# A change to a kernel

A Trainium2 kernel in raw Bass. Each change is traced through the code before it is run; then its result is given, and at the end why.

## The inputs

From the reference program:

~~~python
kernel_name = 'mk_hybrid_d2_jaxref_r8_84f127'
~~~

The reference program's inputs, by name, type and shape:

~~~text
L0_attn_a_x: float32 [2, 1024, 128]
L0_attn_a_x_r: float32 [128]
L0_attn_a_x_w: float32 [128]
L0_attn_a_x_k: float32 [128]
L0_attn_a_x_v: float32 [128]
L0_attn_a_x_a: float32 [128]
L0_attn_a_x_b: float32 [128]
L0_attn_a_x_g: float32 [128]
L0_attn_a_W_r: float32 [128, 128]
L0_attn_a_W_w: float32 [128, 128]
L0_attn_a_W_k: float32 [128, 128]
L0_attn_a_W_v: float32 [128, 128]
L0_attn_a_W_a: float32 [128, 128]
L0_attn_a_W_b: float32 [128, 128]
L0_attn_a_W_g: float32 [128, 128]
L0_attn_a_W_o: float32 [128, 128]
L0_attn_a_b_o: float32 [128]
L0_attn_a_gn_w: float32 [128]
L0_attn_a_gn_b: float32 [128]
L0_attn_b_gamma1: float32 [128]
L0_attn_b_beta1: float32 [128]
L0_attn_b_wq: float32 [128, 16, 8]
L0_attn_b_wk: float32 [128, 16, 8]
L0_attn_b_wv: float32 [128, 16, 8]
L0_attn_b_wo: float32 [16, 8, 128]
L0_attn_b_w1: float32 [128, 512]
L0_attn_b_b1: float32 [512]
L0_attn_b_w2: float32 [512, 128]
L0_attn_b_b2: float32 [128]
L0_ffn_W_router: float32 [128, 4]
L0_ffn_W1: float32 [4, 128, 512]
L0_ffn_b1: float32 [4, 512]
L0_ffn_Wo: float32 [512, 128]
L0_ffn_bo: float32 [128]
L0_ffn_ln_gamma: float32 [128]
L0_ffn_ln_beta: float32 [128]
L1_attn_a_Wq: bfloat16 [1024, 128]
L1_attn_a_bq: bfloat16 [1024]
L1_attn_a_Wk: bfloat16 [1024, 128]
L1_attn_a_bk: bfloat16 [1024]
L1_attn_a_Wv: bfloat16 [1024, 128]
L1_attn_a_bv: bfloat16 [1024]
L1_attn_a_Wo: bfloat16 [128, 1024]
L1_attn_a_bo: bfloat16 [128]
L1_attn_b_in_proj_w: float32 [128, 544]
L1_attn_b_conv_k: float32 [4, 1, 544]
L1_attn_b_conv_b: float32 [544]
L1_attn_b_theta: float32 [1, 1, 32, 8, 1]
L1_attn_b_decay_slopes: float32 [28]
L1_attn_b_anchor_slopes: float32 [4]
L1_attn_b_score_scale: float32 [32]
L1_attn_b_deriv_logits: float32 [3]
L1_attn_b_W_re: float32 [8, 8]
L1_attn_b_W_im: float32 [8, 8]
L1_attn_b_norm_scale: float32 [16]
L1_attn_b_out_proj_w: float32 [256, 128]
L1_ffn_Wq: float32 [128, 2560]
L1_ffn_Wkv: float32 [128, 5120]
L1_ffn_Ws: float32 [128, 40]
L1_ffn_Wd: float32 [128, 40]
L1_ffn_Wo: float32 [64, 640]
~~~

## The kernel

This version passes the check below. Parts that the changes do not touch are left out, as marked.

~~~python
from contextlib import ExitStack, contextmanager
import concourse.bass as bass
import numpy as np
from concourse import mybir
F32 = mybir.dt.float32
BF16 = mybir.dt.bfloat16
ALU = mybir.AluOpType
ACT = mybir.ActivationFunctionType
AX = mybir.AxisListType
P = 128
BATCH = 2
SEQ = 1024
# ... lines 13 to 15 left out
CHUNKS = TOKENS // CHUNK
class Chain:
    def __init__(self, eng, sem):
        self.eng, self.sem, self.n, self.at = eng, sem, 0, 0
# ... lines 20 to 29 left out
    def loop(self, rounds, steps):
        before = self.n
# ... lines 32 to 34 left out
        assert self.n == before + steps, (self.n - before, steps)
        self.n = before + rounds * steps
        self.at = 0
class Core:
# ... lines 39 to 60 left out
    def row(self, ap, tiles=TILES):
        return ap.unsqueeze(1).to_broadcast([P, tiles, ap.shape[-1]])
    def col(self, ap, n=P):
        return ap.unsqueeze(2).to_broadcast([P, ap.shape[1], n])
def dve_norm(core, step, src, dst, square, stat, eps, var_ready, rstd_ready, turn):
    v = core.nc.vector
    step(v.tensor_reduce(stat[:, 0], src[:], AX.X, ALU.add))
    step(v.tensor_scalar(stat[:, 0], stat[:, 0], 1.0 / P, None, ALU.mult))
    step(v.tensor_tensor(dst[:], src[:], core.col(stat[:, 0]), ALU.subtract))
# ... lines 70 to 78 left out
def tile_moments(core, step, src, moments, stat, tiles, eps, var_ready):
    v = core.nc.vector
    for t in tiles:
        step.later(v.bn_stats(moments[:, t, 2:8], src[:, t, :]))
# ... lines 83 to 87 left out
    step(v.tensor_scalar(stat[:, 0, span], moments[:, span, 1], eps, None, ALU.add))
    v.reciprocal(stat[:, 0, span], stat[:, 0, span]).then_inc(var_ready, 1)
def act_tile_rstd(core, act, stat, tiles, var_ready, rstd_ready, turn):
    span = slice(tiles[0], tiles[-1] + 1)
    act.wait_ge(var_ready, turn)
    core.nc.scalar.activation(stat[:, 1, span], stat[:, 0, span], ACT.Sqrt).then_inc(rstd_ready, 1)
def pe_transpose_tiles(core, pe, src, ready, full, empty):
    pe.wait_ge(*ready)
    for g in range(CHUNKS):
        if g >= 2:
            pe.wait_ge(empty[0], empty[1] + g - 1)
        for t in range(4):
            ins = core.nc.tensor.transpose(core.ps[g % 2][:, t * P:(t + 1) * P], src[:, 4 * g + t, :],
                                           core.ident[:])
        ins.then_inc(full, 1)
def act_copy_transposed(core, act, dst, full, empty, turn=0):
    for g in range(CHUNKS):
        act.wait_ge(full, turn + g + 1)
        core.nc.scalar.copy(dst[:, g * CHUNK:(g + 1) * CHUNK], core.ps[g % 2][:]).then_inc(empty, 1)
def load_stage(core):
    nc = core.nc
    with ExitStack() as ctx:
        loaded = core.semaphore(ctx, "residual_in")
        block = core.block(ctx)
        @block.sync
        def _(sp):
            sp.dma_start(core.x[:], core.dram["x"].rearrange("b (t p) c -> p (b t) c", p=P)).then_inc(loaded, 16)
            sp.dma_start(core.ident[:], core.dram["identity"]).then_inc(loaded, 16)
            sp.wait_ge(loaded, 32)
def store_stage(core):
    nc = core.nc
    with nc.semaphore("result_out") as stored, nc.Block() as block:
        @block.sync
        def _(sp):
            sp.dma_start(core.dram["out"].rearrange("b (t p) c -> p (b t) c", p=P), core.x[:]).then_inc(stored, 16)
            sp.wait_ge(stored, 16)
def rwkv_stage(core):
    nc, d = core.nc, core.dram
    H, K = 16, 8
    STEPS = 64
    PER = SEQ // STEPS
    COLS = BATCH * PER
    ROWS = 2 * K
    BLOCK = 8
    PAD = STEPS + BLOCK
    SCAN = ("w", "k", "v", "a", "b", "r")
    ORDER = ("r", "w", "k", "v", "a", "b", "g")
    tag = "rw_"
    with ExitStack() as ctx:
        sb = lambda name, shape, dt=F32: ctx.enter_context(nc.sbuf_tensor(tag + name, shape, dt))
        sem = lambda name: core.semaphore(ctx, tag + name)
        weights = sb("weights", [P, 8, P])
        mix = sb("mix", [P, 7])
        bo, gn = sb("bo", [P, P]), sb("gn", [P, 2])
        head = sb("head", [P, H])
        same = sb("same", [P, P])
        pick = sb("pick", [P, K, P])
        give = sb("give", [P, K, P])
        pool2 = sb("pool2", [P, 2, 2 * H])
        spread2 = sb("spread2", [P, 2, P])
        eye = sb("eye", [P, K])
        seq = {n: sb(n, [P, COLS, PAD]) for n in SCAN}
        g_t = sb("g_t", [P, TOKENS])
        state = sb("state", [P, 2, COLS, ROWS])
        yr = sb("yr", [P, 2, ROWS, COLS, BLOCK])
        kv = sb("kv", [P, 2, K, COLS * BLOCK])
        ya, x1 = sb("ya", [P, 2, PER, ROWS]), sb("x1", [P, 2, PER, ROWS])
        o, yc = sb("o", [P, COLS, PAD]), sb("yc", [P, COLS, PAD])
        borders = sb("borders", [P, COLS, K])
        stat = sb("stat", [P, 4, TILES])
        inv = sb("inv", [P, CHUNK])
        flat_yr = yr[:].rearrange("p i r c s -> p (i r c s)")
        square = flat_yr[:, 0:2048].rearrange("p (t c) -> p t c", c=P)
        diff, mixed = flat_yr[:, 2048:4096], [flat_yr[:, 4096:6144], flat_yr[:, 6144:8192]]
        wide = flat_yr[:, 0:4096].rearrange("p (n c) -> p n c", c=P)
        tight = flat_yr[:, 4096:8192].rearrange("p (n c) -> p n c", c=P)
        loads = sem("loads")
        var_ready, rstd_ready, normed = sem("var_ready"), sem("rstd_ready"), sem("normed")
        xt_full, xt_copied = sem("xt_full"), sem("xt_copied")
        mixed_ready, proj_full, proj_ready = sem("mixed_ready"), sem("proj_full"), sem("proj_ready")
# ... lines 168 to 174 stand in the diff
        fix_ready, fix_full = sem("fix_ready"), sem("fix_full")
        gn_in, gn_full = sem("gn_in"), sem("gn_full")
        res_ready, res_full = sem("res_ready"), sem("res_full")
        dve_step, pool_step = sem("dve_step"), sem("pool_step")
        LOADS = 13
        banks0 = core.banks[:, 0:4, :].rearrange("p k n -> p (k n)")
        banks4 = core.banks[:, 4:8, :].rearrange("p k n -> p (k n)")
        cols = lambda t, off: t[:, :, off:off + STEPS]
        lot = lambda bank, i: core.ps[bank][:, 256 * i:256 * i + 256].rearrange("p (c r) -> p c r", r=ROWS)
        block = core.block(ctx)
        @block.sync
        def _(sp):
            pairs = ((weights[:], d["rw_w"].rearrange("k c n -> c k n")), (mix[:], d["rw_mix"]), (bo[:], d["rw_bo"].partition_broadcast(P)),
                     (gn[:], d["rw_gn"]), (head[:], d["head_mask"]), (same[:], d["rw_same"]), (pick[:], d["rw_pick"]),
                     (give[:], d["rw_give"]), (pool2[:], d["rw_pool2"]), (spread2[:], d["rw_spread2"]), (eye[:], d["rw_eye"]))
            for dst, src in pairs:
                sp.dma_start(dst, src).then_inc(loads, 16)
        @block.tensor
        def _(pe):
            mm = nc.tensor.matmul
            pe_transpose_tiles(core, pe, core.xn, (normed, 1), xt_full, (xt_copied, 0))
            pe.wait_ge(loads, 11 * 16)
            pe.wait_ge(xt_copied, CHUNKS)
            for i in range(7):
                pe.wait_ge(mixed_ready, i + 1)
                for c in range(CHUNKS):
                    if i >= 2:
                        pe.wait_ge(proj_ready, (i - 2) * CHUNKS + c + 1)
                    mm(core.ps[4 * (i % 2) + c], weights[:, i, :], mixed[i % 2][:, c * CHUNK:(c + 1) * CHUNK], start=True,
                       stop=True).then_inc(proj_full, 1)
            pe.wait_ge(proj_ready, 7 * CHUNKS)
            for i, n in enumerate("ab"):
                pe.wait_ge(sq_ready, i + 1)
                for c in range(CHUNKS):
                    ins = mm(core.ps[0][32 * c:32 * c + 32, :], pool2[:, i, :], mixed[i][:, c * CHUNK:(c + 1) * CHUNK],
                             start=(i == 0), stop=(i == 1), tile_position=(0, 32 * c), skip_group_check=True)
            ins.then_inc(sq_full, 1)
            pe.wait_ge(inv_ready, 1)
            for i in range(2):
                if i:
                    pe.wait_ge(unit_ready, 1)
                for c in range(CHUNKS):
                    ins = mm(core.ps[4 + c], spread2[32 * c:32 * c + 32, i, :], inv[32 * c:32 * c + 32, :], start=True, stop=True)
                ins.then_inc(inv_full, 1)
            pe.wait_ge(unit_ready, 2)
            def spread_v(q, s):
                r = s // 2
                ins = mm(core.ps[2 + r % 2][:, (s % 2) * 256:(s % 2 + 1) * 256], give[:, s, :], seq["v"][:, :, q * BLOCK:(q + 1) * BLOCK],
                         start=True, stop=True)
                if s % 2:
                    ins.then_inc(v_full, 1)
            def output(i, row):
                ins = mm(core.ps[4 + row // K][:, 0:256], pick[:, row % K, :], yr[:, i, row],
                         start=(row % K == 0), stop=(row % K == K - 1))
                if row % K == K - 1:
                    ins.then_inc(o_full, 1)
            for s in range(K):
                if s in (4, 6):
                    pe.wait_ge(kv_ready, s // 2 - 1)
                spread_v(0, s)
            pe.sem_inc(o_full, 4)
            for qq in range(STEPS // BLOCK // 2):
                for i in range(2):
                    q = qq * 2 + i
                    todo = list(range(ROWS))
                    for s in range(BLOCK):
                        n = q * BLOCK + s
                        for b in range(BATCH):
                            pe.wait_ge(y_ready, n * 2 + b + 1)
                            mm(core.ps[b][:, 0:256], same[:], ya[:, b].rearrange("p c r -> p (c r)"), start=True, stop=True).then_inc(u_full, 1)
                            if b == 0:
                                if s % 2 == 0:
                                    pe.wait_ge(kv_ready, q * 4 + s // 2 + 3)
                                spread_v(q + 1, s)
                            elif s:
                                if s == 1:
                                    pe.wait_ge(yr_ready, q * BLOCK + 1)
                                    pe.wait_ge(o_copied, q * 2 + 2)
                                for row in todo[:3 if s <= 2 else 2]:
                                    output(1 - i, row)
                                    todo.remove(row)
            pe.wait_ge(yr_ready, STEPS + 1)
            pe.wait_ge(o_copied, STEPS // BLOCK * 2 + 2)
            for row in range(ROWS):
                output(1, row)
            pe.wait_ge(wide_ready, 1)
            for m in range(COLS // 4):
                if m >= 2:
                    pe.wait_ge(wide_copied, m - 1)
                for t in range(4):
                    ins = nc.tensor.transpose(core.ps[m % 2][:, t * P:(t + 1) * P], wide[:, 4 * m + t, :], core.ident[:])
                ins.then_inc(wide_full, 1)
            pe.wait_ge(wide_copied, COLS // 4)
            for c in range(PER - 1):
                pe.wait_ge(border_ready, c + 1)
                for b in range(BATCH):
                    ins = mm(core.ps[2 + c % 2][:, b * K:(b + 1) * K], tight[:, b * PER + c, :], borders[:, b * PER + c, :],
                             start=True, stop=True)
                ins.then_inc(border_full, 1)
            pe.wait_ge(fix_ready, 1)
            pe.wait_ge(o_copied, STEPS // BLOCK * 2 + 4)
            for c in range(COLS):
                ins = mm(core.ps[4 + c // 8][:, (c % 8) * STEPS:(c % 8 + 1) * STEPS], wide[:, c, :], yc[:, c, BLOCK:BLOCK + STEPS],
                         start=True, stop=True)
            ins.then_inc(fix_full, 1)
            pe.wait_ge(gn_in, 1)
            for c in range(CHUNKS):
                ins = mm(core.ps[c], same[:], mixed[0][:, c * CHUNK:(c + 1) * CHUNK], start=True, stop=True)
            ins.then_inc(gn_full, 1)
            pe.wait_ge(gn_in, 2)
            for c in range(CHUNKS):
                ins = mm(core.ps[0][32 * c:32 * c + 32, :], pool2[:, 0, :], mixed[1][:, c * CHUNK:(c + 1) * CHUNK],
                         start=True, stop=True, tile_position=(0, 32 * c), skip_group_check=True)
            ins.then_inc(gn_full, 1)
            pe.wait_ge(inv_ready, 2)
            for c in range(CHUNKS):
                ins = mm(core.ps[4 + c], spread2[32 * c:32 * c + 32, 0, :], inv[32 * c:32 * c + 32, :], start=True, stop=True)
            ins.then_inc(gn_full, 1)
            pe.wait_ge(res_ready, 1)
            for t in range(TILES):
                ins = mm(core.ps[t // 4][:, (t % 4) * P:(t % 4 + 1) * P], mixed[0][:, t * P:(t + 1) * P], weights[:, 7, :],
                         start=True, stop=True)
            ins.then_inc(res_full, 1)
        @block.scalar
        def _(act):
            act_rstd(core, act, stat, var_ready, rstd_ready, 1)
            act_copy_transposed(core, act, core.xt, xt_full, xt_copied)
            func = {"w": (ACT.Sigmoid, -1.0), "k": (ACT.Tanh, 1.0), "g": (ACT.Sigmoid, 1.0)}
            for i, n in enumerate(ORDER):
                for c in range(CHUNKS):
                    act.wait_ge(proj_full, i * CHUNKS + c + 1)
                    src = core.ps[4 * (i % 2) + c]
                    if n == "g":
                        dst = g_t[:, c * CHUNK:(c + 1) * CHUNK]
                    else:
                        off = 1 if n == "r" else 0
                        dst = seq[n][:, 8 * c:8 * c + 8, off:off + STEPS]
                        src = src.rearrange("p (c s) -> p c s", s=STEPS)
                    f, scale = func.get(n, (ACT.Copy, 1.0))
                    nc.scalar.activation(dst, src, f, scale=scale).then_inc(proj_ready, 1)
            act.wait_ge(sq_full, 1)
            nc.scalar.activation(inv[:], core.ps[0], ACT.Sqrt).then_inc(len_ready, 1)
            act.sem_inc(o_copied, 2)
            act.wait_ge(y_ready, 2)
            act.sem_inc(x_copied, 2)
            def copy_outputs(q, i):
                act.wait_ge(o_full, q * 2 + i + 5)
                nc.scalar.copy((o, yc)[i][:, :, q * BLOCK:(q + 1) * BLOCK],
# ... lines 323 to 328 stand in the diff
                    for b in range(BATCH):
                        copy_state(q * BLOCK + s, s, b)
                    if s == 4:
                        copy_outputs(q, 0)
                copy_outputs(q, 1)
            for i in range(2):
                copy_outputs(STEPS // BLOCK, i)
            for m in range(COLS // 4):
                act.wait_ge(wide_full, m + 1)
                nc.scalar.copy(tight[:, 4 * m:4 * m + 4, :], core.ps[m % 2].rearrange("p (t c) -> p t c", c=P)).then_inc(wide_copied, 1)
            act.wait_ge(len_ready, 2)
            nc.scalar.activation(inv[:], inv[:], ACT.Sqrt).then_inc(inv_ready, 1)
        @block.gpsimd
        def _(pool):
            g = nc.gpsimd
            pool.wait_ge(inv_ready, 1)
            step = Chain(pool, pool_step)
            for qq in range(STEPS // BLOCK // 2):
                for i in range(2):
                    q = qq * 2 + i
                    pool.wait_ge(kv_ready, q * 4 + 4)
                    for s in range(BLOCK):
                        n = q * BLOCK + s
# ... lines 352 to 363 stand in the diff
            pool.wait_ge(x_copied, STEPS * 2 + 2)
            g.tensor_tensor(yr[:, 1, :, :, BLOCK - 1].rearrange("p r c -> p c r"), state[:, 1],
                            seq["r"][:, :, STEPS:STEPS + 1].to_broadcast([P, COLS, ROWS]), ALU.mult).then_inc(yr_ready, 1)
        @block.vector
        def _(dve):
            v = nc.vector
            step = Chain(dve, dve_step)
            step(dve_norm(core, step, core.x, core.xn, square, stat, 1e-5, var_ready, rstd_ready, 1))
            dve.sem_inc(normed, 1)
            dve.wait_ge(xt_copied, CHUNKS)
            dve.wait_ge(loads, 11 * 16)
            x_t = core.xt[:].rearrange("p (b s) -> p b s", b=BATCH)
            df = diff.rearrange("p (b s) -> p b s", b=BATCH)
            step(v.tensor_tensor(df[:, :, 1:SEQ], x_t[:, :, 0:SEQ - 1], x_t[:, :, 1:SEQ], ALU.subtract))
            step(v.tensor_scalar(df[:, :, 0:1], x_t[:, :, 0:1], -1.0, None, ALU.mult))
            for i in range(7):
                if i >= 2:
                    dve.wait_ge(proj_full, (i - 1) * CHUNKS)
                v.scalar_tensor_tensor(out=mixed[i % 2], in0=diff, scalar=mix[:, i:i + 1], in1=core.xt[:], op0=ALU.mult,
                                       op1=ALU.add).then_inc(mixed_ready, 1)
            for n in ("k", "v", "a"):
                step(v.memset(seq[n][:, :, STEPS:PAD], 0.0))
            step(v.memset(seq["r"][:, :, 0:1], 0.0))
            step(v.memset(state[:, 1, :, 0:K], 0.0))
            step(v.tensor_copy(state[:, 1, :, K:ROWS], eye[:].unsqueeze(1).to_broadcast([P, COLS, K])))
            dve.wait_ge(proj_ready, 7 * CHUNKS)
            for i, n in enumerate("ab"):
                step(v.tensor_tensor(mixed[i].rearrange("p (c s) -> p c s", s=STEPS), cols(seq[n], 0), cols(seq[n], 0), ALU.mult))
                dve.sem_inc(sq_ready, 1)
            dve.wait_ge(len_ready, 1)
            step(v.tensor_scalar(inv[:], inv[:], 1e-6, None, ALU.max))
            step(v.reciprocal(inv[:], inv[:]))
            dve.sem_inc(inv_ready, 1)
            for i, n in enumerate("ab"):
                dve.wait_ge(inv_full, i + 1)
                step(v.tensor_tensor(cols(seq[n], 0), cols(seq[n], 0), banks4.rearrange("p (c s) -> p c s", s=STEPS), ALU.mult))
                dve.sem_inc(unit_ready, 1)
            step(v.memset(yr[:, 1], 0.0))
            def key_values(q, r, i):
                v.tensor_tensor(kv[:, i, 2 * r:2 * r + 2].rearrange("p v (c s) -> p v c s", s=BLOCK),
                                core.ps[2 + r % 2].rearrange("p (v c s) -> p v c s", v=2, s=BLOCK),
                                seq["k"][:, :, q * BLOCK:(q + 1) * BLOCK].unsqueeze(1).to_broadcast([P, 2, COLS, BLOCK]),
                                ALU.mult).then_inc(kv_ready, 1)
            def times_a(n, b, src):
# ... lines 408 to 418 stand in the diff
                    for s in range(BLOCK):
                        n = q * BLOCK + s
                        for b in range(BATCH):
                            mine = slice(b * PER, (b + 1) * PER)
# ... lines 423 to 431 stand in the diff
            last = state[:, 1]
            dve.wait_ge(o_full, STEPS // BLOCK * 2 + 6)
            step(v.tensor_tensor(wide.rearrange("p n (h k) -> p n h k", k=K), last[:, :, K:ROWS].unsqueeze(2).to_broadcast([P, COLS, H, K]),
                                 head[:].unsqueeze(1).unsqueeze(3).to_broadcast([P, COLS, H, K]), ALU.mult))
            dve.sem_inc(wide_ready, 1)
            border = borders[:].rearrange("p (b c) k -> p b c k", b=BATCH)
            own = last.rearrange("p (b c) r -> p b c r", b=BATCH)
            step(v.memset(border[:, :, 0], 0.0))
            dve.sem_inc(border_ready, 1)
            for c in range(PER - 1):
                dve.wait_ge(border_full, c + 1)
                v.tensor_tensor(border[:, :, c + 1], core.ps[2 + c % 2][:, 0:BATCH * K].rearrange("p (b k) -> p b k", b=BATCH),
                                own[:, :, c, 0:K], ALU.add).then_inc(border_ready, 1)
            dve.wait_ge(border_ready, PER)
            step(v.tensor_tensor(wide.rearrange("p n (h k) -> p n h k", k=K), borders[:].unsqueeze(2).to_broadcast([P, COLS, H, K]),
                                 head[:].unsqueeze(1).unsqueeze(3).to_broadcast([P, COLS, H, K]), ALU.mult))
            dve.sem_inc(fix_ready, 1)
            dve.wait_ge(fix_full, 1)
            out, dev = mixed
            step(v.tensor_tensor(out.rearrange("p (c s) -> p c s", s=STEPS), cols(o, BLOCK), banks4.rearrange("p (c s) -> p c s", s=STEPS), ALU.add))
            dve.sem_inc(gn_in, 1)
            dve.wait_ge(gn_full, 1)
            step(v.scalar_tensor_tensor(out=out, in0=banks0, scalar=-1.0 / K, in1=out, op0=ALU.mult, op1=ALU.add))
            step(v.tensor_tensor(dev, out, out, ALU.mult))
            dve.sem_inc(gn_in, 1)
            dve.wait_ge(gn_full, 2)
            step(v.tensor_scalar(inv[:], core.ps[0], 1.0 / K, 0.00064, ALU.mult, ALU.add))
            step(v.reciprocal(inv[:], inv[:]))
            dve.sem_inc(len_ready, 1)
            dve.wait_ge(gn_full, 3)
            step(v.tensor_tensor(out, out, banks4, ALU.mult))
            step(v.tensor_scalar(out, out, gn[:, 0:1], gn[:, 1:2], ALU.mult, ALU.add))
            step(v.tensor_tensor(out, out, g_t[:], ALU.mult))
            dve.sem_inc(res_ready, 1)
            step(v.tensor_tensor(core.x[:], core.x[:], core.row(bo[:]), ALU.add))
            dve.wait_ge(res_full, 1)
            step(v.tensor_tensor(core.x[:], core.x[:], banks0.rearrange("p (t c) -> p t c", c=P), ALU.add))
def routed_ffn_stage(core, tag):
    nc, d = core.nc, core.dram
    E, I = 4, 512
    IB = I // P
    PARTS = 3
    GAP = 32
    ROWS = GAP * (PARTS - 1) + E
    with ExitStack() as ctx:
        sb = lambda name, shape, dt=F32: ctx.enter_context(nc.sbuf_tensor(tag + name, shape, dt))
        sem = lambda name: core.semaphore(ctx, tag + name)
        w_router = sb("w_router", [P, E])
        w1 = sb("w1", [P, E, I])
        b1, b1_rest, b1_parts = sb("b1", [ROWS, I]), sb("b1_rest", [ROWS, I]), sb("b1_parts", [ROWS, I], BF16)
        wo = sb("wo", [P, IB, P])
        bo, gamma, beta = sb("bo", [P, P]), sb("gamma", [P, P]), sb("beta", [P, P])
        moments, moments2 = sb("moments", [P, TILES, 8]), sb("moments2", [P, TILES, 8])
        stat, stat2 = sb("stat", [P, 2, TILES]), sb("stat2", [P, 2, TILES])
        best, left = sb("best", [P, 4]), sb("left", [P, 4])
        hot = sb("hot", [P, TILES, ROWS])
        hot_t = sb("hot_t", [ROWS, TOKENS], BF16)
        select = sb("select", [E, E, P], BF16)
        xe_t = sb("xe_t", [P, 2, E, CHUNK])
        hidden = sb("hidden", [P, 2, IB, CHUNK])
        y = sb("y", [P, TILES, P])
        router_in, w1_in, b1_in, rows_in = sem("router_in"), sem("w1_in"), sem("b1_in"), sem("rows_in")
        b1_clear, b1_ready, select_ready, hot_clear = sem("b1_clear"), sem("b1_ready"), sem("select_ready"), sem("hot_clear")
        var_ready, rstd_ready, normed = sem("var_ready"), sem("rstd_ready"), sem("normed")
        var2_ready, rstd2_ready = sem("var2_ready"), sem("rstd2_ready")
        xt_full, xt_copied = sem("xt_full"), sem("xt_copied")
        logits_full, hot_ready, hot_full, hot_copied = sem("logits_full"), sem("hot_ready"), sem("hot_full"), sem("hot_copied")
        mask_full, xe_ready = sem("mask_full"), sem("xe_ready")
        h_full, hidden_ready = sem("h_full"), sem("hidden_ready")
        y_full, y_added = sem("y_full"), sem("y_added")
        dve_step = sem("dve_step")
        xt_ps, logits, hot_ps, mask_ps, h_ps, y_ps = core.ps[0], core.ps[1], core.ps[2], core.ps[3:5], core.ps[5:7], core.ps[7]
        tiles_of = lambda c: range(4 * c, 4 * c + 4)
        chunk_of = lambda c: slice(c * CHUNK, (c + 1) * CHUNK)
        block = core.block(ctx)
        @block.sync
        def _(sp):
            sp.dma_start(w_router[:], d["W_router"]).then_inc(router_in, 16)
            sp.dma_start(w1[:], d["W1"].rearrange("e c i -> c e i")).then_inc(w1_in, 16)
            sp.wait_ge(b1_clear, 1)
            for part in range(PARTS):
                sp.dma_start(b1[part * GAP:part * GAP + E], d["b1"]).then_inc(b1_in, 16)
            for dst, src in ((wo[:], d["Wo"].rearrange("(j p) c -> p j c", p=P)), (bo[:], d["bo"].partition_broadcast(P)),
                             (gamma[:], d["gamma"].partition_broadcast(P)), (beta[:], d["beta"].partition_broadcast(P))):
                sp.dma_start(dst, src).then_inc(rows_in, 16)
        @block.tensor
        def _(pe):
# ... lines 519 to 536 left out
            def turn_hot(c):
# ... lines 538 to 540 left out
                for t in range(4):
                    ins = nc.tensor.transpose(hot_ps[0:ROWS, t * P:(t + 1) * P], hot[:, 4 * c + t, :], core.ident[:])
# ... lines 543 to 600 left out
        def _(act):
# ... lines 602 to 604 left out
            def copy_hot(c):
                act.wait_ge(hot_full, c + 1)
                nc.scalar.copy(hot_t[:, chunk_of(c)], hot_ps[0:ROWS, :]).then_inc(hot_copied, 1)
# ... lines 608 to 638 left out
        def _(dve):
# ... lines 640 to 648 left out
            def split_bias():
# ... lines 650 to 653 left out
                step(v.tensor_copy(b1_parts[2 * GAP:ROWS], b1_rest[2 * GAP:ROWS]))
                step(v.tensor_tensor(b1_rest[2 * GAP:ROWS], b1_rest[2 * GAP:ROWS], b1_parts[2 * GAP:ROWS], ALU.subtract))
                v.tensor_copy(b1_parts[2 * GAP:ROWS], b1_rest[2 * GAP:ROWS]).then_inc(b1_ready, 1)
# ... lines 657 to 695 left out
            v.tensor_copy(select[:], core.ident[0:E, 0:E].unsqueeze(2).to_broadcast([E, E, P])).then_inc(select_ready, 1)
# ... lines 697 to 715 left out
def linear_attention_stage(core):
# ... lines 717 to 721 left out
    PER = CHUNKS // BATCH
    tag = "la_"
    with ExitStack() as ctx:
        sb = lambda name, shape, dt=F32: ctx.enter_context(nc.sbuf_tensor(tag + name, shape, dt))
        sem = lambda name: core.semaphore(ctx, tag + name)
# ... lines 727 to 764 left out
        def _(sp):
# ... lines 766 to 768 left out
            for dst, src in ((wq[:], d["la_wq"]), (wkv[:, 0:P], d["la_wk"]), (wkv[:, P:2 * P], d["la_wv"])):
                sp.dma_start(dst, src).then_inc(qkv_in, 16)
            for dst, src in ((head[:], d["head_mask"]), (wo[:], d["la_wo"]), (w1[:], d["la_w1"]),
                             (b1[:], d["la_b1"].rearrange("(j p) -> p j", p=P)),
                             (w2[:], d["la_w2"].rearrange("(j p) c -> p j c", p=P)), (b2[:], d["la_b2"].partition_broadcast(P))):
                with nc.allow_non_contiguous_dma("a bias per partition"):
                    sp.dma_start(dst, src).then_inc(rows_in, 16)
        @block.tensor
        def _(pe):
# ... lines 778 to 800 left out
            def sums(c):
# ... lines 802 to 805 left out
                elif c == PER:
                    pe.wait_ge(sums_ready, 1)
                    pe.wait_ge(att_ready, PER)
                for t in range(4):
                    ins = mm(sums_ps[:, 0:P + 1], k[:, 4 * c + t, :], v1[:, 4 * c + t, :], start=(c % PER == 0 and t == 0),
                             stop=(c % PER == PER - 1 and t == 3))
                if c % PER == PER - 1:
                    ins.then_inc(sums_full, 1)
            def attend(c):
                b = c // PER
# ... lines 816 to 824 left out
            def turn_att(c):
# ... lines 826 to 829 left out
                if c > PER:
                    pe.wait_ge(ln2_copied, c - PER)
# ... lines 832 to 845 left out
            def turn_ln2(c):
                pe.wait_ge(ln2_ready, c + 1)
                pe.wait_ge(att_copied, min(c + PER + 1, CHUNKS))
                if c > PER:
# ... lines 850 to 984 left out
        def _(dve):
            v = nc.vector
            step = Chain(dve, dve_step)
            def normalise(i, c, dst, src, ready):
                dve.wait_ge(rstd_ready[i], c + 1)
                for t in tiles_of(c):
                    step.later(v.tensor_scalar(dst[:, t, :], src[:, t, :], moments[i][:, t, 0:1], stat[i][:, 1, t:t + 1], ALU.subtract, ALU.mult))
                step.wait()
                dve.sem_inc(ready, 1)
            def moments_of(i, c, src, eps):
                tile_moments(core, step, src, moments[i], stat[i], tiles_of(c), eps, var_ready[i])
# ... lines 996 to 1001 left out
            def mask_sums(b):
# ... lines 1003 to 1005 left out
                step.later(v.tensor_tensor(kv[:, b, 0:P].rearrange("p (h c) -> p h c", c=M), sums_ps[:, 0:P].rearrange("p (h c) -> p h c", c=M),
                                           head[:].unsqueeze(2).to_broadcast([P, H, M]), ALU.mult))
                step(v.tensor_tensor(kv[:, b, P:KV], head[:], sums_ps[:, P:P + 1].to_broadcast([P, H]), ALU.mult))
                dve.sem_inc(sums_ready, 1)
            def divide(c):
                dve.wait_ge(num_full, c + 1)
                step(v.reciprocal(recip[:, span(c)], den_ps[c % 2][:, 0:4 * H].rearrange("p (t h) -> p t h", h=H)))
                v.tensor_tensor(att[:, span(c)].rearrange("p t (h c) -> p t h c", c=M), num_ps[c % 2].rearrange("p (t h c) -> p t h c", h=H, c=M),
                                recip[:, span(c)].unsqueeze(3).to_broadcast([P, 4, H, M]), ALU.mult).then_inc(att_ready, 1)
# ... lines 1015 to 1072 left out
class HeadStream:
# ... lines 1074 to 1083 left out
        sem = lambda name: core.semaphore(ctx, tag + name)
# ... lines 1085 to 1132 left out
    def transpose(self, pe, j, h, g, steps):
# ... lines 1134 to 1139 left out
        else:
            before = n - 1
            while before >= 0 and self.home(before) != home:
                before -= 1
            if before >= 0:
                self.wait_copied(pe, before)
                if not self.on_pool[before % 4]:
                    pe.wait_ge(self.lo_dve, self.groups_on(False, before))
# ... lines 1148 to 1218 left out
def attention_stage(core):
# ... lines 1220 to 1223 left out
    with ExitStack() as ctx:
        sb = lambda name, shape, dt=F32: ctx.enter_context(nc.sbuf_tensor(tag + name, shape, dt))
        sem = lambda name: core.semaphore(ctx, tag + name)
# ... lines 1227 to 1239 left out
        STEPS = UNITS * hs.T
# ... lines 1241 to 1256 left out
        def _(sp):
# ... lines 1258 to 1260 left out
            for dst, src in ((bv[:], d["at_bv"].partition_broadcast(P)), (wo_all[:], d["at_wo"].rearrange("(g p) c -> p g c", p=P)),
                             (bo[:], d["at_bo"].partition_broadcast(P))):
                sp.dma_start(dst, src).then_inc(rows_in, 16)
# ... lines 1264 to 1439 left out
        def _(dve):
# ... lines 1441 to 1457 left out
            def rotate(unit, n, src):
# ... lines 1459 to 1463 left out
                v.scalar_tensor_tensor(out=crossed[:, n], in0=src, scalar=bias[:, n // 2, pair:pair + 1],
                                       in1=rope[:, 2 * (n // 2) + 1, chunk_of(n % 2)], op0=ALU.add, op1=ALU.mult).then_inc(crossed_ready, 1)
                v.scalar_tensor_tensor(out=straight[:, n], in0=src, scalar=bias[:, n // 2, pair:pair + 1],
                                       in1=rope[:, 2 * (n // 2), chunk_of(n % 2)], op0=ALU.add, op1=ALU.mult).then_inc(straight_ready, 1)
            def place_values(unit, n, src):
# ... lines 1469 to 1472 left out
                v.tensor_tensor(hs.v[:, 4 * n:4 * n + 4, :, 0:64], src.rearrange("p (t h c) -> p t h c", t=4, h=2),
                                bv[:, pair * P:(pair + 1) * P].rearrange("p (h c) -> p h c", h=2).unsqueeze(1).to_broadcast([P, 4, 2, 64]),
# ... lines 1475 to 1530 left out
def expert_attention_stage(core, tag):
    nc, d = core.nc, core.dram
    H, E, D, TOP = 8, 5, 64, 3
# ... lines 1534 to 1542 left out
    with ExitStack() as ctx:
        sb = lambda name, shape, dt=F32: ctx.enter_context(nc.sbuf_tensor(tag + name, shape, dt))
        sem = lambda name: core.semaphore(ctx, tag + name)
# ... lines 1546 to 1562 left out
        STEPS = UNITS * T
# ... lines 1564 to 1619 left out
        def _(sp):
# ... lines 1621 to 1623 left out
            for dst, src in ((w[:].rearrange("p (k h) n -> p k h n", k=3)[:, :, 2:H],
# ... lines 1625 to 1627 left out
                sp.dma_start(dst, src).then_inc(rest_in, 16)
# ... lines 1629 to 1746 left out
        def _(act):
# ... lines 1748 to 1771 left out
            def place(unit, m, src):
                chunk = slice((m // 2) * CHUNK, (m // 2 + 1) * CHUNK)
                act.wait_ge(qk_full, unit * 4 + m + 1)
                nc.scalar.activation((hs.kt if m % 2 else hs.q)[:, unit % 2, chunk], src, ACT.Copy,
# ... lines 1776 to 1814 left out
        def _(pool):
# ... lines 1816 to 1830 left out
            def route(j):
# ... lines 1832 to 1836 left out
                step(g.tensor_tensor(routed[:], hs.o[:, unit % BATCH, t].unsqueeze(2).to_broadcast([P, 2, E, D]),
                                     mask[:, unit // BATCH, 1, 2 * tile:2 * tile + 2, :].unsqueeze(3).to_broadcast([P, 2, E, D]), ALU.mult))
# ... lines 1839 to 1871 left out
        def _(dve):
# ... lines 1873 to 1885 left out
            def choose(pairs, tiles, experts):
                own, count, behind = part(gate, pairs, tiles), part(mask, pairs, tiles), tight(lost, pairs, tiles)
                beat = [tight(beats[e], pairs, tiles) for e in range(E - 1)]
                for e in experts:
                    step.later(v.tensor_tensor(beat[e], own[:, :, :, e:e + 1].to_broadcast([P, *own.shape[1:3], E - 1 - e]), own[:, :, :, e + 1:E],
# ... lines 1891 to 1902 left out
            def apply_gates(n, bank):
# ... lines 1904 to 1911 left out
                v.tensor_tensor(qk_product[:, tile % 2, kind] if kind < 2 else v_product[:, tile % 2],
                                core.banks[:, bank:bank + 2, 0:ED].rearrange("p h (e c) -> p h e c", c=D),
                                gate[:, tile // (T * BATCH), 1 if kind == 0 else 0, row:row + 2, :].unsqueeze(3).to_broadcast([P, 2, E, D]),
# ... lines 1915 to 1990 left out
def ssm_stage(core):
    nc, d = core.nc, core.dram
    K, H = 32, 8
# ... lines 1994 to 2000 left out
    with ExitStack() as ctx:
        sb = lambda name, shape, dt=F32: ctx.enter_context(nc.sbuf_tensor(tag + name, shape, dt))
        sem = lambda name: core.semaphore(ctx, tag + name)
# ... lines 2004 to 2045 left out
        def _(sp):
# ... lines 2047 to 2054 left out
            for dst, src in pairs:
                with nc.allow_non_contiguous_dma("small constants"):
                    sp.dma_start(dst, src).then_inc(loads, 16)
# ... lines 2058 to 2147 left out
        def _(dve):
# ... lines 2149 to 2180 left out
            for i in range(2):
                step(v.tensor_tensor(w_diag[:, i].rearrange("p (k h) -> p k h", h=H), head[:].unsqueeze(2).to_broadcast([P, 16, H]),
                                     w_rep[:, i].unsqueeze(1).to_broadcast([P, 16, H]), ALU.mult))
# ... lines 2184 to 2201 left out
            step(v.tensor_tensor(score[:], score[:], weight[:].unsqueeze(1).to_broadcast([K, BATCH, SEQ]), ALU.mult))
# ... lines 2203 to 2333 left out
~~~

## The check

Each version is built for the chip and then run in the instruction-level simulator with its race detector on. The run must end, and the outputs must be finite and agree with the reference within bounds. A version can fail by a data race, a semaphore race, a deadlock, NaN or inf, wrong values, a read of memory that it has not written, or a refusal by the build. The simulator fills memory that was never written with NaN and refuses most reads of bytes that still belong to an earlier tile.

## Change 1, to the kernel above

~~~diff
--- before.py
+++ after.py
@@ -168,7 +168,7 @@
         sq_ready, sq_full, len_ready, inv_ready, inv_full, unit_ready = (sem(n) for n in (
             "sq_ready", "sq_full", "len_ready", "inv_ready", "inv_full", "unit_ready"))
         y_ready, u_full, x1_ready, x_ready = sem("y_ready"), sem("u_full"), sem("x1_ready"), sem("x_ready")
-        x_copied = sem("x_copied")
+        x_copied, decayed = sem("x_copied"), sem("decayed")
         yr_ready, v_full, kv_ready, o_full, o_copied = (sem(n) for n in ("yr_ready", "v_full", "kv_ready", "o_full", "o_copied"))
         wide_ready, wide_full, wide_copied, border_full, border_ready = (sem(n) for n in (
             "wide_ready", "wide_full", "wide_copied", "border_full", "border_ready"))
@@ -323,6 +323,8 @@
                                core.ps[4 + i][:, 0:256].rearrange("p (c s) -> p c s", s=BLOCK)).then_inc(o_copied, 1)
             def copy_state(n, s, b):
                 act.wait_ge(y_ready, n * 2 + b + 3)
+                if b:
+                    act.wait_ge(decayed, min(n + 2, STEPS))
                 nc.scalar.copy(state[:, s % 2, b * PER:(b + 1) * PER], lot(6 + b, s % 2)).then_inc(x_copied, 1)
             for q in range(STEPS // BLOCK):
                 for s in range(BLOCK):
@@ -352,12 +354,16 @@
                         before = state[:, 1 - s % 2]
                         for b in range(BATCH):
                             mine = slice(b * PER, (b + 1) * PER)
-                            pool.wait_ge(x_copied, n * 2 + b + 1)
-                            step(g.tensor_tensor(x1[:, b], before[:, mine], seq["w"][:, mine, n:n + 1].to_broadcast([P, PER, ROWS]), ALU.mult))
+                            if b == 0:
+                                pool.wait_ge(x_copied, n * 2 + 1)
+                                step(g.tensor_tensor(x1[:, 0], before[:, mine], seq["w"][:, mine, n:n + 1].to_broadcast([P, PER, ROWS]), ALU.mult))
+                            else:
+                                pool.wait_ge(decayed, n + 1)
                             g.tensor_tensor(x1[:, b, :, 0:K], x1[:, b, :, 0:K],
                                             kv[:, i].rearrange("p v (c s) -> p c v s", s=BLOCK)[:, mine, :, s], ALU.add).then_inc(x1_ready, 1)
                         if s == 1:
                             pool.wait_ge(o_full, q * 2 + 2)
+                        pool.wait_ge(x_copied, n * 2 + 2)
                         j, slot = (i, s - 1) if s else (1 - i, BLOCK - 1)
                         g.tensor_tensor(yr[:, j, :, :, slot].rearrange("p r c -> p c r"), before,
                                         seq["r"][:, :, n:n + 1].to_broadcast([P, COLS, ROWS]), ALU.mult).then_inc(yr_ready, 1)
@@ -408,11 +414,15 @@
                 mine = slice(b * PER, (b + 1) * PER)
                 v.tensor_tensor(ya[:, b], src, seq["a"][:, mine, n:n + 1].to_broadcast([P, PER, ROWS]),
                                 ALU.mult).then_inc(y_ready, 1)
+            def decay(n, src):
+                v.tensor_tensor(x1[:, 1], src, seq["w"][:, PER:2 * PER, n:n + 1].to_broadcast([P, PER, ROWS]),
+                                ALU.mult).then_inc(decayed, 1)
             for r in range(4):
                 dve.wait_ge(v_full, r + 1)
                 key_values(0, r, 0)
             for b in range(BATCH):
                 times_a(0, b, state[:, 1, b * PER:(b + 1) * PER])
+            decay(0, state[:, 1, PER:2 * PER])
             for qq in range(STEPS // BLOCK // 2):
                 for i in range(2):
                     q = qq * 2 + i
@@ -423,9 +433,13 @@
                             dve.wait_ge(u_full, n * 2 + b + 1)
                             step(v.tensor_tensor(lot(b, 1), lot(b, 0), seq["b"][:, mine, n:n + 1].to_broadcast([P, PER, ROWS]), ALU.mult))
                             dve.wait_ge(x1_ready, n * 2 + b + 1)
+                            if b:
+                                dve.wait_ge(x_copied, n * 2 + 2)
                             v.tensor_tensor(lot(6 + b, s % 2), lot(b, 1), x1[:, b], ALU.add).then_inc(x_ready, 1)
                             dve.wait_ge(x_ready, n * 2 + b + 1)
                             times_a(n + 1, b, lot(6 + b, s % 2))
+                            if b and n + 1 < STEPS:
+                                decay(n + 1, lot(6 + b, s % 2))
                         if s % 2:
                             dve.wait_ge(v_full, q * 4 + s // 2 + 5)
                             key_values(q + 1, s // 2, 1 - i)
~~~

### Trace

1. The diff, in order.
 - Hunk 1 adds a semaphore `decayed`.
 - Hunk 2 (ACT, `copy_state`): for `b == 1` a wait on `decayed` >= `min(n + 2, STEPS)` precedes the copy of `lot(7, s % 2)` (bank 7) to `state`.
 - Hunk 3 (pool): the multiply by `w` stays only for `b == 0`. For `b == 1` pool waits `decayed` >= n+1. The wait on `x_copied` >= 2n+2 moves to just before the `yr` product.
 - Hunk 4 (DVE): `decay(n, src)` writes `x1[:, 1]` from `src` and `seq["w"][:, 16:32, n]`, and increments `decayed`. `decay(0, ...)` reads `state[:, 1, 16:32]`.
 - Hunk 5 (DVE): `x_copied` >= 2n+2 is waited for before the `b == 1` add, and `decay(n + 1, lot(7, s % 2))` follows `times_a` for n up to 62.

2. Counts of `x_copied`. ACT does `act.sem_inc(x_copied, 2)`, then one increment per copy. After copy(n, 0) the value is 2n+3, after copy(n, 1) it is 2n+4. The state before step n is therefore present for batch 0 at 2n+1 and for batch 1 at 2n+2. At n=0 these are 1 and 2, both met by the initial 2. At n=63 they are 127 and 128.

3. Counts of `decayed`. `decay(0)` makes it 1 and `decay(n + 1)` makes it n+2. The last call is at n=62, giving 64. Pool waits for n+1, so 1 at n=0, 9 at n=8, 64 at n=63. ACT waits for 2 at n=0, 64 at n=62 and `min(65, 64)` = 64 at n=63. All targets are reached, and only DVE increments this semaphore, in queue order. No second incrementer can satisfy a wait early.

4. Does pool now read half-written state? At n=5, b=0, it waits `x_copied` >= 11, which is copy(4, 0), and reads `before[:, 0:16]` only. Batch 1 of `before` is no longer read there. The `yr` product reads all 32 columns, behind `pool.wait_ge(x_copied, n * 2 + 2)`, which is 12, copy(4, 1). Both reads are covered.

5. Who owns `x1[:, 1]`? In step n DVE adds `x1[:, 1]` to `lot(1, 1)`, increments `x_ready`, and waits `dve.wait_ge(x_ready, n * 2 + b + 1)`. Only then does `decay(n + 1)` overwrite it. The Trainium skill warns that the Vector pipeline's DRAIN does not make a same-engine read-after-write safe; here the wait is on the completed add. Pool's in-place add for step n finished by `x1_ready` >= 2n+2, which DVE waited for earlier. Pool's next in-place add waits `decayed` >= n+2, so it sees the full product.

6. Is the DVE read of columns `K:ROWS`, which pool never touches, ordered after `decay`? At step n+1 DVE waits `x1_ready` >= 2n+4. Pool raises it only after its own wait on `decayed` >= n+2. The chain decay, pool add, DVE add carries completion of the DVE write back to DVE. Both halves are covered.

7. `decay(0)`: `state[:, 1]` is written by the memset and `tensor_copy` under `step`; the body of `Chain` is left out, but `times_a(0, ...)`, unchanged from the version that passes, already reads these bytes from the same point in the queue. `seq["w"]` is written by ACT activations and `dve.wait_ge(proj_ready, 7 * CHUNKS)` has passed. The `w` buffer has columns 0 to 63 written; the guard `n + 1 < STEPS` stops the index at 63. So no unwritten column 64 is read, although `times_a(64)` does read `a` there, which was memset.

8. Bank 7: can DVE and ACT meet? The Trainium skill's PSUM page counts even two reads of one bank by two engines as a collision. `times_a` raises `y_ready` before `decay` reads bank 7, so `y_ready` alone would let ACT in. The added `act.wait_ge(decayed, min(n + 2, STEPS))` holds copy(n, 1) until `decay(n + 1)` is complete. At n=63 no decay exists, and `y_ready` >= 130 is the last bank-7 read by DVE.

9. The reverse direction: DVE writes `lot(7, ...)` at step n+1 while ACT may still copy `lot(7, ...)` of step n. Formerly pool's `x_copied` wait for batch 1 preceded `x1_ready`, so it protected this. Now pool skips it, but DVE waits `x_copied` >= 2(n+1)+2 = 2n+4, exactly copy(n, 1). Bank 6 still runs through pool: `x_copied` >= 2n+3 before the `b == 0` `x1_ready`.

10. State overwritten too soon? copy(n, 0) writes `state[:, n % 2, 0:16]`, which pool's `yr` product of step n-1 read. The copy waits `y_ready` >= 2n+3, reached after `x1_ready` >= 2n+1, raised by pool's batch-0 add of step n. That add is behind the `yr` product on the pool queue and behind its `step` wait. The GPSIMD page gives each core its own partitions and has it take N+1 only after its share of N; an instruction completes when all eight are done. So the later add's completion implies the product's. The product itself still stands before it after the change. For copy(n, 1) the condition is `x1_ready` >= 2n+2, later still. `decay(0)` reads `state[:, 1, 16:32]`; the first overwrite is copy(1, 1), after `decayed` >= 3.

11. `x1[:, 0]`: pool's multiply for step n+1 waits copy(n, 0), which waited `y_ready` 2n+3. DVE issued that `times_a` after waiting `x_ready` for the add that read `x1[:, 0]`. Ordered.

12. A cycle? Take n=8. DVE in batch 1 waits `u_full` 18, `x1_ready` 18, `x_copied` 18. Pool's `x1_ready` 18 needs `decayed` 9, issued by DVE at the end of step 7. `x_copied` 18 is copy(7, 1), needing `y_ready` 18 and `decayed` 9, both from step 7. All point backwards. At s=1 pool's `o_full` wait still stands after both `x1_ready` increments, so DVE is not newly held. At s=7 `key_values(q + 1, ...)` follows `decay`, and nothing `decay` needs comes from it. At s=4 ACT's `copy_outputs(q, 0)` stands after copy(n, 1) as before and gains no prerequisite from a later DVE step: its `yr` inputs need only copies already queued ahead of it.

13. Operands: `decay` has one PSUM input `[P, 16, 16]`, one SBUF broadcast `[P, 16, 1]` widened to 16, and an SBUF output `[P, 16, 16]`. The PSUM rule of at most one PSUM tensor input is kept; fp32 throughout. Arithmetic is the same product as before, since ACT's copy is fp32. No buffer is added. One extra semaphore is taken in a stage that already has a few dozen, well inside 256 by the printed names; the body of `core.semaphore` is left out.

14. Weighing: each dependency pool used to carry for batch 1 has a replacement. The riskiest new access is the read of bank 7 by `decay` after `y_ready` has been raised; it closes with `act.wait_ge(decayed, min(n + 2, STEPS))`, with `dve.wait_ge(x_copied, n * 2 + 2)` guarding the write. No fault was found; the forecast is that the version passes.

Verdict before the run: it passes the check (chance of passing: 92 in 100).

### Result

The version passed the check. It also gave the right result on a Trainium2 chip.

## Why change 1 passed

A near version read memory that it had not written, or went out of bounds:

~~~text
RuntimeError: Attempt to read data for sbuf tensor rw_w (id: 21) accessed memory that's uninitialized
~~~

From that version to this one:

~~~diff
--- before.py
+++ after.py
@@ -325,5 +325,5 @@
                 act.wait_ge(y_ready, n * 2 + b + 3)
                 if b:
-                    act.wait_ge(decayed, n + 2)
+                    act.wait_ge(decayed, min(n + 2, STEPS))
                 nc.scalar.copy(state[:, s % 2, b * PER:(b + 1) * PER], lot(6 + b, s % 2)).then_inc(x_copied, 1)
             for q in range(STEPS // BLOCK):
@@ -439,5 +439,5 @@
                             dve.wait_ge(x_ready, n * 2 + b + 1)
                             times_a(n + 1, b, lot(6 + b, s % 2))
-                            if b:
+                            if b and n + 1 < STEPS:
                                 decay(n + 1, lot(6 + b, s % 2))
                         if s % 2:
~~~

The change moves the batch 1 multiply by `w` from Pool to DVE, reading bank 7 in every call but `decay(0, ...)`. It could break most easily at the end of the loop. `seq` tiles have `PAD` = 72 columns, but ACT writes `seq["w"]` only in columns 0 to 63, and the memset of `STEPS:PAD` covers `"k", "v", "a"`. So `times_a(64, ...)` may read column 64 of `a`, while `decay(64, ...)` would read a column of `w` that nothing wrote. `if b and n + 1 < STEPS` stops the calls at `decay(63, ...)`. The near version had `if b:`, and its message names `rw_w` as uninitialized, which is that read. With 64 calls the count ends at 64, so ACT's last target can be at most 64, which `min(n + 2, STEPS)` gives; 65 would never come (that mix was not run).

The other risks close in the code. `act.wait_ge(decayed, ...)` keeps ACT out of bank 7 until `decay` has read it; the bank collision rule is a skill page's. `dve.wait_ge(x_copied, n * 2 + 2)` replaces the protection that Pool's old wait gave before DVE rewrites bank 7. Pool waits for `decayed` >= n+1 before its in-place add, and for `x_copied` >= 2n+2 before reading both halves of `before`.

The trace in hindsight. The forecast was right. Step 7 decided the near version's fault: columns 0 to 63 of `w` are written and the guard stops the index at 63. Steps 3, 8 and 9 close the counts and bank 7; recounted, 64, 130 and 2n+4 hold. Step 13 is false for one call: "`decay` has one PSUM input" does not fit `decay(0, ...)`, whose source is `state[:, 1, PER:2 * PER]`, so both its inputs lie in SBUF; it has no PSUM input and stays legal. Steps 7 and 10 rest partly on the left-out body of `Chain`, step 13 on that of `core.semaphore`. The passes in the simulator and on the chip gave right results there, though a chip run alone does not prove every order.

To carry over. When a multiply moves to an engine that works one step ahead, check which columns of each padded operand are written at the last index, and bound the final waits to the number of calls really made. Also re-home each wait that the old engine carried for the others.
